# A change to a kernel

A Trainium2 kernel in raw Bass. Each change is traced through the code before it is run; then its result is given, and at the end why.

## The inputs

From the reference program:

~~~python
kernel_name = 'mk_macaron_d1_jaxref_r8_90a7e0'
_drawn_inputs = setup_inputs
def setup_inputs(seed: int=0):
    np.random.seed(seed)
    _w = jnp.asarray
    def _L0_attn_setup():
        import jax, jax.numpy as jnp
        import numpy as np
        N_HEAD = 16
        EPS = 1e-05
        ROPE_BASE = 10000.0
        key = jax.random.key(seed)
        ks = jax.random.split(key, 6)
        B, T, C = (2, 256, 128)
        s = 0.02
        return {'x': jax.random.normal(ks[0], (B, T, C), dtype=jnp.float32), 'wq': jax.random.normal(ks[1], (C, C), dtype=jnp.float32) * s, 'wk': jax.random.normal(ks[2], (C, C), dtype=jnp.float32) * s, 'wv': jax.random.normal(ks[3], (C, C), dtype=jnp.float32) * s, 'wproj': jax.random.normal(ks[4], (C, C), dtype=jnp.float32) * s, 'g_rms': jnp.ones((C // N_HEAD,), dtype=jnp.float32)}
    _L0_attn_in = _L0_attn_setup()
    def _L0_ffn_setup():
        import jax, jax.numpy as jnp
        import numpy as np
        D_MODEL, D_FF, N_EXP = (128, 512, 8)
        key = jax.random.key(seed)
        ks = jax.random.split(key, 8)
        s = lambda fan_in: 1.0 / np.sqrt(fan_in)
        x = jax.random.normal(ks[0], (4, 256, D_MODEL), dtype=jnp.float32)
        Wr = jax.random.uniform(ks[1], (N_EXP, D_MODEL), jnp.float32, -s(D_MODEL), s(D_MODEL))
        br = jax.random.uniform(ks[2], (N_EXP,), jnp.float32, -s(D_MODEL), s(D_MODEL))
        W1 = jax.random.uniform(ks[3], (N_EXP, D_FF, D_MODEL), jnp.float32, -s(D_MODEL), s(D_MODEL))
        b1 = jax.random.uniform(ks[4], (N_EXP, D_FF), jnp.float32, -s(D_MODEL), s(D_MODEL))
        W2 = jax.random.uniform(ks[5], (N_EXP, D_MODEL, D_FF), jnp.float32, -s(D_FF), s(D_FF))
        b2 = jax.random.uniform(ks[6], (N_EXP, D_MODEL), jnp.float32, -s(D_FF), s(D_FF))
        return {'x': x, 'Wr': Wr, 'br': br, 'W1': W1, 'b1': b1, 'W2': W2, 'b2': b2}
    _L0_ffn_in = _L0_ffn_setup()
    _d = {'L0_attn_x': _L0_attn_in['x'], 'L0_attn_wq': _L0_attn_in['wq'], 'L0_attn_wk': _L0_attn_in['wk'], 'L0_attn_wv': _L0_attn_in['wv'], 'L0_attn_wproj': _L0_attn_in['wproj'], 'L0_attn_g_rms': _L0_attn_in['g_rms'], 'L0_ffn_Wr': _L0_ffn_in['Wr'], 'L0_ffn_br': _L0_ffn_in['br'], 'L0_ffn_W1': _L0_ffn_in['W1'], 'L0_ffn_b1': _L0_ffn_in['b1'], 'L0_ffn_W2': _L0_ffn_in['W2'], 'L0_ffn_b2': _L0_ffn_in['b2']}
    _x0 = _d['L0_attn_x']
    _d['L0_attn_x'] = jax.random.normal(jax.random.fold_in(jax.random.key(seed), 1), (16, 256, 128), dtype=_x0.dtype)
    del _x0
    return _d
def setup_inputs(seed=0):
    import zlib
    import numpy as np
    out = dict(_drawn_inputs(seed))
    spreads = {'L0_attn_g_rms': (1.0, 0.6)}
    factors = {'L0_attn_wq': 6.196, 'L0_attn_wk': 8.0, 'L0_attn_wv': 5.443, 'L0_attn_wproj': 5.307}
    for name, (base, spread) in spreads.items():
        noise = np.random.default_rng([zlib.crc32(name.encode()), seed]).standard_normal(out[name].shape)
        drawn = base * np.exp(spread * noise) if base else spread * noise
        out[name] = jnp.asarray(drawn.astype(out[name].dtype))
    for name, factor in factors.items():
        out[name] = (out[name] * factor).astype(out[name].dtype)
    return out
~~~

## The kernel

This version passes the check below. Parts that the changes do not touch are left out, as marked.

~~~python
import concourse.bass as bass
from concourse import mybir
from contextlib import ExitStack
import numpy as np
P = 128
SEQ_TILES = 2
N_SEQ = 16
N_TILES = N_SEQ * SEQ_TILES
T = SEQ_TILES * P
N_HEAD = 16
HD = P // N_HEAD
N_EXP = 8
D_FF = 512
FC = D_FF // P
EPS = 1e-5
S_TILES = N_TILES + N_EXP - 1
CH = 4
N_CHUNK = N_TILES // CH
GH = 4
N_GRP = N_HEAD // GH
R_XS = 7
R_WS = 3
R_YS = 3
LEAD = 5
SPLIT = 3 * HD
R_QK = 8
R_V = 5
MAX_LEAD = 6
QKT_LEAD = 7
FIRST = -20
N_LOT = 1 + N_CHUNK
XN4_LATE = -2
HIGH_AT = {-12: 0, -5: 1}
GATHER_STEP = [-14, -14, -10, -10, -9, -5, -3, -1, -6, -3, -2, 1, 2, 5, 6, 9, 10, 13, 14, 17, 18, 21, 22, 25]
def program(nc, x, wqkvT, wpT, g_rms, wrT, br, w1T, b1, w2T, b2,
            ident, before, ones, expert_rank, tile_start, rope_cos, rope_sin, out):
    F32, F32R, I32, BF16 = mybir.dt.float32, mybir.dt.float32r, mybir.dt.int32, mybir.dt.bfloat16
    ALU, ACT, AX = mybir.AluOpType, mybir.ActivationFunctionType, mybir.AxisListType.X
    ds = bass.ds
    rows = nc.dram_tensor("rows", [N_TILES * P, 2 * P], F32).ap()
    mid = nc.dram_tensor("mid", [S_TILES * P, P], F32).ap()
# ... lines 42 to 44 left out
    with ctx:
        def sb(name, shape, dt=F32):
            return ctx.enter_context(nc.sbuf_tensor(name, shape, dt))
        def pb(name, shape=(P, 512), dt=F32):
            return ctx.enter_context(nc.psum_tensor(name, list(shape), dt))
        def sem(name):
            return ctx.enter_context(nc.semaphore(name))
        XX = sb("XX", [P, N_TILES, 2 * P])
        X, XN = XX[:, :, 0:P], XX[:, :, P:2 * P]
# ... lines 54 to 58 left out
        WrC = Wqkv[:, 2 * P:2 * P + N_EXP]
        Wp = sb("Wp", [P, P + N_EXP])
        WpT = sb("WpT", [P, P])
        Unit = sb("Unit", [P, P])
        Wr = sb("Wr", [P, N_EXP])
        Br = sb("Br", [P, N_EXP])
        I = sb("I", [P, P])
# ... lines 66 to 110 left out
        TokI = sb("TokI", [P, S_TILES], I32)
        Xs = sb("Xs", [P, R_XS, 2 * P])
        Pt = sb("Pt", [P, 2, GH, SEQ_TILES, T])
        XsT = Pt[:, 0, 2, 0, :].rearrange("p (u t) -> p u t", u=2)
        Ws = Pt[:, 1].rearrange("p h c t -> p h (c t)")
        W1 = sb("W1", [P, N_EXP * D_FF])
        Bs = sb("Bs", [P, 2, FC])
        HsT = Pt[:, 0, 0:2].rearrange("p h c (k t) -> p h (c k) t", t=P)
        Ys = Pt[:, 0, 3].rearrange("p c (k t) -> p (c k) t", t=P)
        QkRaw = sb("QkRaw", [P, 2, SEQ_TILES, 2 * P + N_EXP])
        Vg = sb("Vg", [P, R_V, SEQ_TILES, N_GRP, GH * 32 + HD + 1])
# ... lines 122 to 128 left out
        HL = sb("HL", [P, 2, 2, SEQ_TILES, N_HEAD, 4, HD], F32R)
# ... lines 130 to 136 left out
        PS = pb("PS", [P, 8, 512])
# ... lines 138 to 152 left out
        wr_centred = sem("wr_centred")
        wpT_ps = sem("wpT_ps")
        wpT_ready = sem("wpT_ready")
        wpr_ps = sem("wpr_ps")
        wpr_ready = sem("wpr_ready")
        std_ready = sem("std_ready")
        logit_in = sem("logit_in")
# ... lines 160 to 174 left out
        b2_ready = sem("b2_ready")
        xs_in = [sem(f"xs_in{u}") for u in range(R_XS)]
        ws_ready = sem("ws_ready")
        xsT_ps = sem("xsT_ps")
        xsT_ready = sem("xsT_ready")
        bs_ready = sem("bs_ready")
        xb_ready = sem("xb_ready")
# ... lines 182 to 184 left out
        y_ps = sem("y_ps")
        y_ready = sem("y_ready")
        y_kept = [sem(f"y_kept{u}") for u in range(R_YS)]
        y_out = [sem(f"y_out{u}") for u in range(R_YS)]
        mid_in = [sem(f"mid_in{i}") for i in range(N_LOT + 1)]
        lot_stats = sem("lot_stats")
# ... lines 191 to 213 left out
        N_ALL = N_SEQ * N_GRP
        END = N_ALL + 9
        LOT = [None, slice(0, 2), slice(2, CH)] + [slice(CH * c, CH * c + CH) for c in range(1, N_CHUNK)]
        LN = [slice(0, N_TILES)] + LOT[1:] + [slice(0, N_TILES)]
        STATS_AT = {(-15, -4, 1)[c - 1] if c < 4 else 8 * c - 26: c + 2 for c in range(1, N_CHUNK)}
        ROOT_AT = {(-14, -3, 2)[c - 1] if c < 4 else 8 * c - 23: c + 2 for c in range(1, N_CHUNK)}
        POOL_LOTS = 6
        EARLY = 8
        GATHER_AT = {}
        for j in range(EARLY, N_TILES):
            GATHER_AT.setdefault(GATHER_STEP[j - EARLY], []).append(j)
        FILL = {-18: 40, -16: 1, -14: 4, -13: 0, -12: 3, -10: 4, -9: 3, -8: 3, -7: 4, -6: 3, -5: 2, -4: 2, -3: 1, -2: 2, -1: 1}
        def lot(j):
            return 1 if j < 2 else 2 + j // CH if j >= CH else 2
        HIGH, LOW = ((0, slice(0, 3, 2)), (1, slice(0, 2))), ((0, 1), (1, 2))
        def group(m):
            return 0 <= m < N_ALL
        def seq(n, lead):
            b, r = divmod(n + lead, N_GRP)
            return b if r == 0 and 0 <= b < N_SEQ else -1
        def score_bank(m, pair):
            return 4 if pair else 0 if m % 2 and group(m + MAX_LEAD) else 2
        def max_bank(m, pair):
            return 2 * ((m + pair) % 2)
# ... lines 238 to 251 left out
        def count(first, n, u):
            return len([t for t in range(first, n + 1) if t % R_YS == u])
        @block.sync
        def _(sp):
# ... lines 256 to 269 left out
            for g in range(N_GRP):
                for h in range(GH):
                    at = 2 * GH * HD * (g // 2) + 2 * HD * h + HD * (g % 2)
                    sp.dma_start(Wp[at:at + HD, 0:P], wpT[HD * (GH * g + h):HD * (GH * g + h + 1), :]).then_inc(wp_in, 16)
            def experts(k):
                K0 = k * S_TILES
                for c in range(N_CHUNK):
                    a, b = c * CH, (c + 1) * CH
                    sp.wait_ge(xn_ready, N_CHUNK * k + c + 1)
                    sp.dma_start(row_tiles[:, a:b, :], XX[:, a:b, :]).then_inc(rows_out[c], 16)
                if k == 0:
                    for s in range(S_TILES):
                        sp.wait_ge(y_ready, s + 1)
                        sp.dma_start(mid[s * P:(s + 1) * P, :], Ys[:, s % R_YS, :]).then_inc(y_kept[s % R_YS], 16)
            experts(0)
            for b in range(N_SEQ):
# ... lines 286 to 289 left out
            experts(1)
            for u in range(R_YS):
                sp.wait_ge(y_out[u], 16 * count(S_TILES, 2 * S_TILES - 1, u))
        @block.gpsimd
        def _(pool):
            nc.gpsimd.iota(Col[:], [[1, P]], channel_multiplier=0, allow_small_or_imprecise_dtypes=True).then_inc(const_done, 1)
            nc.gpsimd.iota(TileCol[:], [[1, S_TILES]], channel_multiplier=0, allow_small_or_imprecise_dtypes=True).then_inc(const_done, 1)
            nc.gpsimd.iota(FromEnd[:], [[-1, N_TILES]], base=N_TILES, channel_multiplier=0, allow_small_or_imprecise_dtypes=True).then_inc(const_done, 1)
            nc.gpsimd.iota(Row[:], [[0, 1]], channel_multiplier=1, allow_small_or_imprecise_dtypes=True).then_inc(const_done, 1)
            nc.gpsimd.memset(Xs[:], 0.0).then_inc(const_done, 1)
            nc.gpsimd.memset(Smax[:], 0.0).then_inc(const_done, 1)
            nc.gpsimd.memset(HL[:, :, :, :, :, 3, :].rearrange("p u q t h d -> p (u q t h) d").bitcast(F32), 0.0).then_inc(const_done, 1)
# ... lines 302 to 308 left out
            def experts(k):
                K0 = k * S_TILES
                def gather(t):
                    n = K0 + t
                    u = n % R_XS
                    if n >= R_XS:
                        pool.wait_ge(xsT_ps, n - R_XS + 1)
                        pool.wait_ge(y_ready, n - R_XS + 1)
                    pool.indirect_dma_start(
                        Xs[:, u, :], None, rows,
                        bass.IndirectOffsetOnAxis(ap=TokI[:, t:t + 1], axis=0),
                        bounds_check=N_TILES * P - 1, oob_is_err=False).then_inc(xs_in[u], 16)
                def scatter(t):
                    n = K0 + t
                    u = n % R_YS
                    pool.wait_ge(y_ready, n + 1)
                    pool.indirect_dma_start(
                        out, bass.IndirectOffsetOnAxis(ap=TokI[:, t:t + 1], axis=0),
                        Ys[:, u, :], None,
                        bounds_check=N_TILES * P - 1, oob_is_err=False).then_inc(y_out[u], 16)
                pool.wait_ge(tok_ready, k + 1)
                for c in range(N_CHUNK):
                    pool.wait_ge(rows_out[c], 16 * (k + 1))
                for t in range(S_TILES + k * LEAD):
                    if t < S_TILES:
                        gather(t)
                    if k and t >= LEAD:
                        scatter(t - LEAD)
            def fetch(j):
                pool.indirect_dma_start(
                    X[:, j, :], None, mid,
                    bass.IndirectOffsetOnAxis(ap=SlotI[:, j:j + 1], axis=0),
                    bounds_check=S_TILES * P - 1, oob_is_err=False).then_inc(mid_in[lot(j)], 16)
# ... lines 342 to 357 left out
            experts(0)
            for u in range(R_YS):
                pool.wait_ge(y_kept[u], 16 * count(0, S_TILES - 1, u))
            for j in range(EARLY):
# ... lines 362 to 419 left out
            experts(1)
        @block.tensor
        def _(pe):
            def turn_chunk(c, bank):
                for u in range(CH):
                    last = nc.tensor.transpose(PS[:, bank, u * P:(u + 1) * P], X[:, CH * c + u, :], I[:])
                last.then_inc(xnT_ps, 1)
            def logits(c, bank):
                pe.wait_ge(xnT_ready, c + 1)
                for u in range(CH):
                    j = CH * c + u
                    last = nc.tensor.matmul(PS[:, bank, j * N_EXP:(j + 1) * N_EXP],
                                            XnT[:, c % 2, u * P:(u + 1) * P], WrC,
                                            start=True, stop=True)
                last.then_inc(logits_ps, 1)
            def totals(k):
                pe.wait_ge(totals_ready, k + 1)
                tot = Seen[:, N_TILES - 1, :]
                nc.tensor.matmul(PS[:, 3, 0:N_EXP], Before[:], tot, start=True, stop=True)
                nc.tensor.matmul(PS[:, 3, N_EXP:2 * N_EXP], Ones[:], tot, start=True, stop=True).then_inc(counts_ps, 1)
            def invert(k):
                pe.wait_ge(ids_ready, 2 * k + 2)
                for j in range(N_TILES):
                    if j % (N_TILES // 2) == 0:
                        pe.wait_ge(at_col, 2 * k + 2 * j // N_TILES + 1)
                    last = nc.tensor.matmul(PS[:, 3, 0:2 * S_TILES], AtCol[:, j, :],
                                            Ids[:, j, :, :].rearrange("p a t -> p (a t)"),
                                            start=(j == 0), stop=(j == N_TILES - 1))
                last.then_inc(tok_ps, 1)
            def experts(k):
                K0 = k * S_TILES
                def x_transpose(t):
                    n = K0 + t
                    pe.wait_ge(xs_in[n % R_XS], 16 * (n // R_XS + 1))
                    if n >= 2:
                        pe.wait_ge(xsT_ready, n - 1)
                    nc.tensor.transpose(PS[:, n % 2, 0:P], Xs[:, n % R_XS, P:2 * P], I[:]).then_inc(xsT_ps, 1)
                def up(t):
                    n = K0 + t
                    pe.wait_ge(xsT_ready, n + 1)
                    pe.wait_ge(ws_ready, n + 1)
                    if n >= 2:
                        pe.wait_ge(hA_ready, n - 1)
                        pe.wait_ge(hB_ready, n - 1)
                    for c in range(FC):
                        last = nc.tensor.matmul(PS[:, 2 + 2 * (n % 2) + c // 2, (c % 2) * P:(c % 2 + 1) * P],
                                                Ws[:, n % R_WS, c * P:(c + 1) * P], XsT[:, n % 2, :],
                                                start=True, stop=True)
                    last.then_inc(h_ps, 1)
                def down(t):
                    n = K0 + t
                    e = pe.value_load(ExpI[0:1, t:t + 1], min_val=0, max_val=N_EXP - 1)
                    pe.wait_ge(hA_ready, n + 1)
                    pe.wait_ge(hB_ready, n + 1)
                    if n >= 2:
                        pe.wait_ge(y_ready, n - 1)
                    for c in range(FC):
                        last = nc.tensor.matmul(PS[:, 6 + n % 2, 0:P], HsT[:, n % 2, c, :],
                                                W2[:, ds(e * D_FF + c * P, P)], start=(c == 0), stop=(c == FC - 1))
                    last.then_inc(y_ps, 1)
                pe.wait_ge(slots_ready, k + 1)
                x_transpose(0)
                for t in range(S_TILES + 1):
                    if t < S_TILES:
                        up(t)
                    if t + 1 < S_TILES:
                        x_transpose(t + 1)
                    if t >= 1:
                        down(t - 1)
            def fill_const(count):
                for _ in range(count):
                    nc.tensor.matmul(PS[:, 7, :], Col[:], Col[:].unsqueeze(1).to_broadcast([P, 4, P]), start=True, stop=True)
            pe.wait_ge(turn_in, 16 * 2)
            pe.wait_ge(unit_ready, 1)
            nc.tensor.matmul(PS[:, 5, 0:N_EXP], Unit[:], Wr[:], start=True, stop=True).then_inc(wr_sum, 1)
            pe.wait_ge(const_done, 1)
            for c in range(N_CHUNK + 1):
                if c < N_CHUNK:
                    pe.wait_ge(x_in[c], 16)
                    if c >= 2:
                        pe.wait_ge(xnT_ready, c - 1)
                    turn_chunk(c, c % 2)
# ... lines 502 to 506 left out
            pe.wait_ge(b1_in, 16)
            nc.tensor.transpose(PS[:, 4, 0:N_EXP * FC], B1rows[:], I[0:N_EXP * FC, 0:N_EXP * FC]).then_inc(b1_ps, 1)
            fill_const(8)
            totals(0)
# ... lines 511 to 515 left out
            def project_qkv(b, tt):
                if tt == 0:
                    pe.wait_ge(emptied7, use7["turn", N_GRP * b - 17])
                if use6[f"qkv{tt}", b] > 1:
                    pe.wait_ge(emptied6, use6[f"qkv{tt}", b] - 1)
                nc.tensor.matmul(PS[:, 6, 0:3 * P + N_EXP], XnT[:, b % 2, tt * P:(tt + 1) * P], Wqkv[:],
                                 start=True, stop=True).then_inc(filled6, 1)
            def qk_transpose(m):
                b, g = divmod(m, N_GRP)
# ... lines 525 to 531 left out
                for qk in range(2):
                    for tt in range(SEQ_TILES):
                        v = HL[:, u, qk, tt, heads].bitcast(F32).rearrange("p h s d -> p (h s d)")
                        last = nc.tensor.transpose(PS[:, 7, qk * T + tt * P:qk * T + (tt + 1) * P], v, I[:])
                last.then_inc(filled7, 1)
            def max_scores(m, pair):
# ... lines 538 to 545 left out
                for tt in range(SEQ_TILES):
                    for h in (2 * pair, 2 * pair + 1):
                        rows = slice(32 * h, 32 * h + SPLIT)
                        last = nc.tensor.matmul(PS[:, max_bank(m, pair) + h % 2, tt * T:(tt + 1) * T],
                                                QkT[rows, m % R_QK, 0, tt * P:(tt + 1) * P],
                                                QkT[rows, m % R_QK, 1, :], start=True, stop=True)
                last.then_inc(smax_ps, 1)
            def max_transpose(b):
                pe.wait_ge(smax_ready, 2 * N_GRP * (b + 1))
                if not group(N_GRP * b - 2 + MAX_LEAD):
                    pe.wait_ge(emptied7, use7["nmaxT", b] - 1)
                for tt in range(SEQ_TILES):
                    last = nc.tensor.transpose(PS[:, 7, tt * P:(tt + 1) * P], Smax[:, b % 2, tt, :], I[:])
                last.then_inc(filled7, 1)
            def scores(m):
# ... lines 561 to 565 left out
                for c in range(SEQ_TILES):
                    for h in range(GH):
                        rows = slice(32 * h, 32 * h + SPLIT + 1)
                        last = nc.tensor.matmul(PS[:, score_bank(m, h // 2) + h % 2, c * T:(c + 1) * T],
                                                QkT[rows, m % R_QK, 1, c * P:(c + 1) * P],
                                                QkT[rows, m % R_QK, 0, :], start=True, stop=True)
                last.then_inc(score_ps, 1)
            def values(m):
# ... lines 574 to 579 left out
                for c in range(SEQ_TILES):
                    for h in range(GH):
                        at = (GH * 32 + HD + 1) * g + 32 * h - (HD + 1) * (g % 2)
                        last = nc.tensor.matmul(PS[32 * h:32 * h + 32, 6, 0:T], weights[:, c, at:at + 32], Pt[:, m % 2, h, c, :],
                                                start=(m % 2 == 0 and c == 0), stop=(m % 2 == 1 and c == SEQ_TILES - 1))
                if m % 2 == 1:
                    last.then_inc(filled6, 1)
            def y_transpose(b):
                pe.wait_ge(emptied6, use6["yu", 2 * b + 1])
                for tt in range(SEQ_TILES):
                    for p in range(2):
                        at = (2 * tt + p) * P
                        last = nc.tensor.transpose(PS[:, 7, at:at + P], YuT[:, (2 * b + p) % N_GRP, tt * P:(tt + 1) * P], I[:])
                last.then_inc(filled7, 1)
            def turn(n):
                b, c = seq(n, -7), seq(n, 17)
                if b >= 0:
                    pe.wait_ge(emptied7, use7["yb", b])
                    for tt in range(SEQ_TILES):
                        last = nc.tensor.transpose(PS[:, 7, tt * P:(tt + 1) * P], Yn[:, tt, :], I[:])
                if c >= 0:
                    pe.wait_ge(xn_seq, c + 1)
                    for tt in range(SEQ_TILES):
                        last = nc.tensor.transpose(PS[:, 7, T + tt * P:T + (tt + 1) * P], XN[:, SEQ_TILES * c + tt, :], I[:])
                last.then_inc(filled7, 1)
            def project(b):
                pe.wait_ge(emptied7, use7["turn", N_GRP * b + 7])
                if b == 0:
                    pe.wait_ge(wpr_ready, 1)
                for tt in range(SEQ_TILES):
                    last = nc.tensor.matmul(PS[:, 7, tt * (P + N_EXP):(tt + 1) * (P + N_EXP)], YnT[:, tt * P:(tt + 1) * P], Wp[:],
                                            start=True, stop=True)
                last.then_inc(filled7, 1)
            def fill(n):
                for _ in range(FILL.get(n, 0)):
                    nc.tensor.matmul(PS[:, 5, :], AtCol[:, 0, :], AtCol[:, 0:4, :].rearrange("p j d -> p (j d)"),
                                     start=True, stop=True)
            pe.wait_ge(wp_in, 16 * N_HEAD)
            pe.wait_ge(xsT_ready, S_TILES)
            nc.tensor.transpose(PS[:, 1, 0:P], Wp[:, 0:P], I[:]).then_inc(wpT_ps, 1)
            pe.wait_ge(wpT_ready, 1)
            nc.tensor.matmul(PS[:, 1, P:P + N_EXP], WpT[:], WrC, start=True, stop=True).then_inc(wpr_ps, 1)
            for n in range(FIRST, END):
                fill(n)
                if group(n):
                    scores(n)
                if group(n + MAX_LEAD):
                    max_scores(n + MAX_LEAD, 0)
                elif n % N_GRP != 3 and ("yb", seq(n, -5)) in use7:
                    pe.wait_ge(emptied7, use7["yb", seq(n, -5)] - 1)
                if seq(n, -5) >= 0:
                    y_transpose(seq(n, -5))
                if seq(n, 2) >= 0:
                    max_transpose(seq(n, 2))
                if seq(n, -8) >= 0:
                    project(seq(n, -8))
                if ("turn", n) in use7:
                    turn(n)
                if group(n - 1):
                    values(n - 1)
                if group(n + QKT_LEAD) and not group(n - 1):
                    qk_transpose(n + QKT_LEAD)
                if group(n + MAX_LEAD):
                    max_scores(n + MAX_LEAD, 1)
                if group(n + QKT_LEAD) and group(n - 1):
                    qk_transpose(n + QKT_LEAD)
# ... lines 646 to 653 left out
        def _(act):
            def copy(dst, src):
                return nc.scalar.activation(dst, src, ACT.Copy)
            def inverse_deviation(i):
                r = LN[i]
                act.wait_ge(ln_var, i + 1)
                nc.scalar.activation(LnVar[:, r], Var[:, r], ACT.Ln).then_inc(ln_log, 1)
                act.wait_ge(ln_log, i + 1)
                nc.scalar.activation(Rstd[:, r], LnVar[:, r], ACT.Exp, scale=-0.5).then_inc(ln_rstd, 1)
                if 1 <= i <= N_LOT:
                    nc.scalar.activation(Std[:, r], LnVar[:, r], ACT.Exp, scale=0.5).then_inc(std_ready, 1)
            def chunk_copy(c, bank):
                act.wait_ge(xnT_ps, c + 1)
                if c >= 2:
                    act.wait_ge(logits_ps, c - 1)
                copy(XnT[:, c % 2, :], PS[:, bank, :]).then_inc(xnT_ready, 1)
            def normalise_rows(k, c):
                if c == 0:
                    act.wait_ge(ln_shift, k + 1)
                for j in range(CH * c, CH * (c + 1)):
                    last = nc.scalar.activation(XN[:, j, :], X[:, j, :], ACT.Identity,
                                                bias=NegMr[:, j:j + 1], scale=Rstd[:, j:j + 1])
                last.then_inc(xn_ready, 1)
            def ids(k):
                act.wait_ge(at_tile, k + 1)
                act.wait_ge(const_done, 11)
                if k:
                    act.wait_ge(tok_ps, k)
                nc.scalar.activation(Ids[:, :, 1, :], AtTile[:], ACT.Copy, scale=Row[:, 0:1]).then_inc(ids_ready, 1)
            def experts(k):
                K0 = k * S_TILES
                def x_evacuate(t):
                    n = K0 + t
                    act.wait_ge(xsT_ps, n + 1)
                    if n >= 2:
                        act.wait_ge(h_ps, n - 1)
                    copy(XsT[:, n % 2, :], PS[:, n % 2, 0:P]).then_inc(xsT_ready, 1)
                def relu(t):
                    n = K0 + t
                    act.wait_ge(h_ps, n + 1)
                    act.wait_ge(bs_ready, n + 1)
                    if n >= 2:
                        act.wait_ge(y_ps, n - 1)
                    for c in range(2):
                        last = nc.scalar.activation(HsT[:, n % 2, c, :], PS[:, 2 + 2 * (n % 2), c * P:(c + 1) * P],
                                                    ACT.Relu, bias=Bs[:, n % 2, c:c + 1])
                    last.then_inc(hA_ready, 1)
                def w_copy(t):
                    n = K0 + t
                    e = act.value_load(ExpI[0:1, t:t + 1], min_val=0, max_val=N_EXP - 1)
                    if n >= R_WS:
                        act.wait_ge(h_ps, n - R_WS + 1)
                    copy(Ws[:, n % R_WS, :], W1[:, ds(e * D_FF, D_FF)]).then_inc(ws_ready, 1)
                act.wait_ge(slots_ready, k + 1)
                act.wait_ge(w_in, 16 * 8)
                for t in range(R_WS):
                    w_copy(t)
                x_evacuate(0)
                for t in range(S_TILES):
                    relu(t)
                    if t + 1 < S_TILES:
                        x_evacuate(t + 1)
                    if t + R_WS < S_TILES:
                        w_copy(t + R_WS)
            nc.scalar.preload_act_table_set("natural_log_exp_and_others")
            for c in range(N_CHUNK):
                if c == N_CHUNK // 2:
                    inverse_deviation(0)
                chunk_copy(c, c % 2)
                if c > N_CHUNK // 2:
                    normalise_rows(0, c - N_CHUNK // 2 - 1)
            act.wait_ge(b1_ps, 1)
            copy(B1T[:], PS[:, 4, 0:N_EXP * FC]).then_inc(b1_ready, 1)
            for c in range(N_CHUNK // 2 - 1, N_CHUNK):
                normalise_rows(0, c)
            ids(0)
            experts(0)
            act.wait_ge(wpT_ps, 1)
            copy(WpT[:], PS[:, 1, 0:P]).then_inc(wpT_ready, 1)
            inverse_deviation(1)
            inverse_deviation(2)
            def exps(m, pair):
                if pair == 0:
                    act.wait_ge(score_ps, m + 1)
                nc.scalar.activation(Pt[:, m % 2, 2 * pair:2 * pair + 2, :, :].rearrange("p h c t -> p (h c t)"),
                                     PS[:, score_bank(m, pair):score_bank(m, pair) + 2, :].rearrange("p h t -> p (h t)"),
                                     ACT.Exp, bias=1.0).then_inc(exp_ready, 1)
            def yu_copy(j):
                b = j // 2
                act.wait_ge(filled6, use6["yu", j])
                if b >= 2:
                    act.wait_ge(filled7, use7["yb", b - 2])
                copy(YuT[:, j % N_GRP, :], PS[:, 6, 0:T]).then_inc(emptied6, 1)
            def max_copy(b):
                act.wait_ge(filled7, use7["nmaxT", b])
                if b >= 2:
                    act.wait_ge(score_ps, N_GRP * (b - 1))
                nc.scalar.activation(NmaxT[:, b % 2, :], PS[:, 7, 0:T], ACT.Copy, bias=-1.0, scale=-1.0).then_inc(emptied7, 1)
            def turn_copy(n):
                b, c = seq(n, -7), seq(n, 17)
                act.wait_ge(filled7, use7["turn", n])
                if b >= 0:
                    last = copy(YnT[:], PS[:, 7, 0:T])
                if c >= 0:
                    if c >= 2:
                        act.wait_ge(filled6, use6["qkv1", c - 2])
                    last = copy(XnT[:, c % 2, 0:T], PS[:, 7, T:2 * T])
                last.then_inc(emptied7, 1)
            def qkv_copy(b, tt):
# ... lines 763 to 770 left out
                nc.scalar.activation(Sq[:, b % 2, :, tt, :], qk, ACT.Square)
                copy(QkRaw[:, b % 2, tt, :], PS[:, 6, 0:2 * P + N_EXP])
                copy(Vg[:, b % R_V, tt, :, 0:GH * 32].rearrange("p k (h r) -> p k h r", r=32)[:, :, :, 0:HD],
                     PS[:, 6, 2 * P + N_EXP:3 * P + N_EXP].rearrange("p (k h d) -> p k h d", k=N_GRP, d=HD)).then_inc(emptied6, 1)
            def qkT_copy(m):
                act.wait_ge(filled7, use7["qkT", m])
                if m >= R_QK:
                    act.wait_ge(score_ps, m - R_QK + 1)
                copy(QkT[:, m % R_QK].rearrange("p q t -> p (q t)"), PS[:, 7, :]).then_inc(emptied7, 1)
            def inverse_root(b):
                u = b % 2
                act.wait_ge(ss_ready, b + 1)
                if b >= 2:
                    act.wait_ge(rn_ready, b - 1)
                nc.scalar.activation(Rr[:, u], Ss[:, u], ACT.Ln).then_inc(ln_ready, 1)
                act.wait_ge(ln_ready, b + 1)
                nc.scalar.activation(Rr[:, u], Rr[:, u], ACT.Exp, scale=-0.5).then_inc(rr_ready, 1)
            def high(b):
                u, n = b % 2, SEQ_TILES * N_HEAD
                act.wait_ge(rn_ready, b + 1)
                for qk, slots in HIGH:
                    hl = HL[:, u, qk].rearrange("p t h s d -> p (t h) s d")
                    last = copy(hl[:, :, slots, :], Rn[:, u, n * qk:n * qk + n].unsqueeze(2).to_broadcast([P, n, 2, HD]))
                last.then_inc(hi_ready, 1)
            for n in range(FIRST, END):
# ... lines 796 to 821 left out
            experts(1)
        @block.vector
        def _(dve):
            def link(ins):
                links[0] += 1
                ins.then_inc(step_done, 1)
                dve.wait_ge(step_done, links[0])
            links = [0]
            tt_, ts_ = nc.vector.tensor_tensor, nc.vector.tensor_scalar
            def stats(r, done):
                for j in range(r.start, r.stop):
                    last = nc.vector.bn_stats(St[:, j, :], X[:, j, :])
                last.then_inc(done, 1)
            def layernorm(i):
                r = LN[i]
                if 1 <= i <= N_LOT:
                    dve.wait_ge(lot_stats, i)
                else:
                    dve.wait_ge(stats_done, N_CHUNK + (N_SEQ if i else 0))
                tt_(Mean[:, r], St[:, r, 1], St[:, r, 4], ALU.add)
                tt_(Dm[:, r], St[:, r, 1], St[:, r, 4], ALU.subtract)
                link(tt_(Var[:, r], St[:, r, 2], St[:, r, 5], ALU.add))
                ts_(Mean[:, r], Mean[:, r], 0.5, None, ALU.mult)
                link(tt_(Dm[:, r], Dm[:, r], Dm[:, r], ALU.mult))
                link(nc.vector.scalar_tensor_tensor(out=Var[:, r], in0=Dm[:, r], scalar=P / 4.0, in1=Var[:, r],
                                                    op0=ALU.mult, op1=ALU.add))
                ts_(Var[:, r], Var[:, r], 1.0 / P, EPS, ALU.mult, ALU.add).then_inc(ln_var, 1)
            def row_shift(k):
                dve.wait_ge(ln_rstd, (N_LOT + 1) * k + 1)
                nc.vector.scalar_tensor_tensor(out=NegMr[:], in0=Mean[:], scalar=-1.0, in1=Rstd[:],
                                               op0=ALU.mult, op1=ALU.mult).then_inc(ln_shift, 1)
            def route(k):
# ... lines 854 to 864 left out
                link(tt_(Lg[:], Lg[:], over_tiles(Br[:]), ALU.add))
                link(nc.vector.tensor_reduce(Mx[:], Lg[:], AX, ALU.max))
                link(tt_(Hot[:], Lg[:], over_experts(Mx[:]), ALU.is_ge))
                link(tt_(Lg[:], Hot[:], over_tiles(Rank[:]), ALU.mult))
                link(nc.vector.tensor_reduce(Mx[:], Lg[:], AX, ALU.max))
                link(tt_(Hot[:], over_tiles(Rank[:]), over_experts(Mx[:]), ALU.is_equal))
                for e in range(N_EXP):
                    last = nc.vector.tensor_tensor_scan(Seen[:, :, e], OneCol[:], Hot[:, :, e], 0.0, ALU.mult, ALU.add)
                last.then_inc(totals_ready, 1)
                dve.wait_ge(counts_ps, k + 1)
                link(ts_(PadI[:], PS[:, 3, N_EXP:2 * N_EXP], float(P - 1), None, ALU.add))
                shift = P.bit_length() - 1
                link(ts_(PadI[:], PadI[:], shift, shift, ALU.logical_shift_right, ALU.logical_shift_left))
                link(nc.vector.tensor_copy(Pad[:], PadI[:]))
                link(nc.vector.tensor_tensor_scan(End[:], OneCol[:, 0:N_EXP], Pad[:], 0.0, ALU.mult, ALU.add))
                link(nc.vector.scalar_tensor_tensor(out=Base[:], in0=End[:], scalar=-1.0, in1=Pad[:],
                                                    op0=ALU.add, op1=ALU.subtract))
                link(tt_(Base[:], Base[:], PS[:, 3, 0:N_EXP], ALU.add))
                link(tt_(Seen[:], Seen[:], over_tiles(Base[:]), ALU.add))
                link(tt_(Seen[:], Seen[:], Hot[:], ALU.mult))
                link(nc.vector.tensor_reduce(SlotF[:], Seen[:], AX, ALU.add))
                link(nc.vector.tensor_copy(SlotI[:], SlotF[:]))
                ts_(Mod[:], SlotI[:], P - 1, None, ALU.bitwise_and)
                link(ts_(Div[:], SlotI[:], P.bit_length() - 1, None, ALU.logical_shift_right))
                nc.vector.tensor_copy(ModF[:], Mod[:])
                dve.wait_ge(const_done, 11)
                link(nc.vector.tensor_copy(DivF[:], Div[:]))
                if k:
                    dve.wait_ge(ids_ready, 2 * k)
# ... lines 894 to 904 left out
                link(tt_(ExpC[:], End[0:1, :].unsqueeze(1).to_broadcast(shape_t),
                         Start[:].unsqueeze(2).to_broadcast(shape_t), ALU.is_le))
                link(nc.vector.tensor_reduce(ExpF[:], ExpC[:], AX, ALU.add))
                ts_(ExpI[:], ExpF[:], float(N_EXP - 1), None, ALU.min).then_inc(slots_ready, 1)
                if k == 0:
# ... lines 910 to 913 left out
                dve.wait_ge(tok_ps, k + 1)
                link(nc.vector.tensor_copy(TokLo[:], PS[:, 3, S_TILES:2 * S_TILES]))
                link(nc.vector.scalar_tensor_tensor(out=TokF[:], in0=PS[:, 3, 0:S_TILES], scalar=-float(P), in1=TokLo[:],
                                                    op0=ALU.mult, op1=ALU.add))
                ts_(TokI[:], TokF[:], float(N_TILES * P), None, ALU.add).then_inc(tok_ready, 1)
            def experts(k):
                K0 = k * S_TILES
                def load(t):
                    n = K0 + t
                    e = dve.value_load(ExpI[0:1, t:t + 1], min_val=0, max_val=N_EXP - 1)
                    if n >= 2:
                        dve.wait_ge(hA_ready, n - 1)
                        dve.wait_ge(hB_ready, n - 1)
                    nc.vector.tensor_copy(Bs[:, n % 2, :], B1T[:, ds(e * FC, FC)]).then_inc(bs_ready, 1)
                    dve.wait_ge(xs_in[n % R_XS], 16 * (n // R_XS + 1))
                    xs = Xs[:, n % R_XS, 0:P]
                    tt_(xs, xs, B2[:, ds(e * P, P)], ALU.add).then_inc(xb_ready, 1)
                def relu(t):
                    n = K0 + t
                    dve.wait_ge(h_ps, n + 1)
                    dve.wait_ge(bs_ready, n + 1)
                    if n >= 2:
                        dve.wait_ge(y_ps, n - 1)
                    for c in range(2, FC):
                        last = ts_(HsT[:, n % 2, c, :], PS[:, 3 + 2 * (n % 2), (c - 2) * P:(c - 1) * P],
                                   Bs[:, n % 2, c:c + 1], 0.0, ALU.add, ALU.max)
                    last.then_inc(hB_ready, 1)
                def output(t):
                    n = K0 + t
                    dve.wait_ge(y_ps, n + 1)
                    dve.wait_ge(xb_ready, n + 1)
                    if n >= R_YS:
                        if n - R_YS < S_TILES:
                            dve.wait_ge(y_kept[n % R_YS], 16 * count(0, n - R_YS, n % R_YS))
                        else:
                            dve.wait_ge(y_out[n % R_YS], 16 * count(S_TILES, n - R_YS, n % R_YS))
                    nc.vector.scalar_tensor_tensor(out=Ys[:, n % R_YS, :], in0=PS[:, 6 + n % 2, 0:P], scalar=0.5,
                                                   in1=Xs[:, n % R_XS, 0:P],
                                                   op0=ALU.mult, op1=ALU.add).then_inc(y_ready, 1)
                load(0)
                for t in range(S_TILES + 1):
                    if t < S_TILES:
                        relu(t)
                    if t + 1 < S_TILES:
                        load(t + 1)
                    if t >= 1:
                        output(t - 1)
            def reload(i):
                dve.wait_ge(mid_in[i], 16 * (LOT[i].stop - LOT[i].start))
                stats(LOT[i], lot_stats)
            nc.vector.memset(Unit[:], 1.0).then_inc(unit_ready, 1)
            link(nc.vector.memset(OneCol[:], 1.0))
            dve.wait_ge(turn_in, 16 * 2)
            dve.wait_ge(wr_sum, 1)
            nc.vector.scalar_tensor_tensor(out=WrC, in0=PS[:, 5, 0:N_EXP], scalar=-1.0 / P, in1=Wr[:],
                                           op0=ALU.mult, op1=ALU.add).then_inc(wr_centred, 1)
            for c in range(N_CHUNK):
                dve.wait_ge(x_in[c], 16)
                stats(slice(CH * c, CH * c + CH), stats_done)
            layernorm(0)
            row_shift(0)
            route(0)
            experts(0)
            half = HD // 2
            for qk in range(2):
                scale = HD ** -0.5 if qk == 0 else 1.0
                for a, c in ((0, half), (half, 0)):
                    wide = [P, SEQ_TILES, half]
                    g_same = G8[:, a:a + half].unsqueeze(1).to_broadcast(wide)
                    g_swap = G8[:, c:c + half].unsqueeze(1).to_broadcast(wide)
                    nc.vector.scalar_tensor_tensor(out=RopeA[:, :, qk, a:a + half], in0=Cos[:, :, a:a + half],
                                                   scalar=scale, in1=g_same, op0=ALU.mult, op1=ALU.mult)
                    last = nc.vector.scalar_tensor_tensor(out=RopeB[:, :, qk, a:a + half], in0=Sin[:, :, a:a + half],
                                                          scalar=scale, in1=g_swap, op0=ALU.mult, op1=ALU.mult)
            last.then_inc(tables_ready, 1)
            dve.wait_ge(tables_ready, 1)
            dve.wait_ge(wpr_ps, 1)
            nc.vector.tensor_copy(Wp[:, P:P + N_EXP], PS[:, 1, P:P + N_EXP]).then_inc(wpr_ready, 1)
            reload(1)
            layernorm(1)
            def xn(b):
                dve.wait_ge(ln_rstd, lot(SEQ_TILES * b) + 1)
                for j in range(SEQ_TILES * b, SEQ_TILES * (b + 1)):
                    last = ts_(XN[:, j, :], X[:, j, :], Mean[:, j:j + 1], Rstd[:, j:j + 1],
                               ALU.subtract, ALU.mult)
                last.then_inc(xn_seq, 1)
            def sums(b):
                u = b % 2
                dve.wait_ge(emptied6, use6["qkv1", b])
                if b >= 2:
                    dve.wait_ge(rr_ready, b - 1)
                nc.vector.tensor_reduce(Ss[:, u], Sq[:, u].rearrange("p q t (h d) -> p (q t h) d", d=HD),
                                        AX, ALU.add).then_inc(ss_sum, 1)
                dve.wait_ge(ss_sum, b + 1)
                ts_(Ss[:, u], Ss[:, u], 1.0 / HD, EPS, ALU.mult, ALU.add).then_inc(ss_ready, 1)
            def normalise(b):
                u = b % 2
                dve.wait_ge(rr_ready, b + 1)
                dve.wait_ge(rot_ready, SEQ_TILES * (b + 1))
                if b >= 2:
                    dve.wait_ge(hl_ready, b - 1)
                n = SEQ_TILES * 2 * N_HEAD
                tt_(Rn[:, u], Rot[:, u].rearrange("p q t (h d) -> p (q t h) d", d=HD),
                    Rr[:, u].unsqueeze(2).to_broadcast([P, n, HD]), ALU.mult).then_inc(rn_ready, 1)
            def low(b):
                u, n = b % 2, SEQ_TILES * N_HEAD
                dve.wait_ge(hi_ready, b + 1)
                for qk, lo in LOW:
                    hl = HL[:, u, qk].rearrange("p t h s d -> p (t h) s d")
                    last = tt_(hl[:, :, lo, :], Rn[:, u, n * qk:n * qk + n], hl[:, :, 0, :].bitcast(F32), ALU.subtract)
                last.then_inc(hl_ready, 1)
            def maxima(m, pair):
                b, g = divmod(m, N_GRP)
                dve.wait_ge(smax_ps, 2 * m + pair + 1)
                if b >= 2:
                    dve.wait_ge(filled7, use7["nmaxT", b - 2])
                at = 64 * pair + g
                nc.vector.tensor_reduce(Smax[:, b % 2, :, at:at + 33:32].rearrange("p t h -> p h t"),
                                        PS[:, max_bank(m, pair):max_bank(m, pair) + 2, :].rearrange("p h (t s) -> p h t s", s=T),
                                        AX, ALU.max).then_inc(smax_ready, 1)
            def y_normalise(b):
                dve.wait_ge(filled7, use7["yb", b])
                yb = PS[:, 7, :].rearrange("p (n r) -> p n r", r=32)[:, :, 0:2 * (HD + 1)].rearrange("p n (j r) -> p n j r", j=2)
                nc.vector.reciprocal(Rden[:], yb[:, :, :, HD]).then_inc(rden_ready, 1)
                dve.wait_ge(rden_ready, b + 1)
                if b >= 1:
                    dve.wait_ge(filled7, use7["turn", N_GRP * (b - 1) + 7])
                tt_(Yn[:].rearrange("p t (n j d) -> p (t n) j d", j=2, d=HD), yb[:, :, :, 0:HD],
                    Rden[:].unsqueeze(3).to_broadcast([P, SEQ_TILES * N_HEAD // 2, 2, HD]), ALU.mult)\
                    .then_inc(emptied7, 1)
            def residual(b):
                dve.wait_ge(filled7, use7["proj", b])
                xs = X[:, SEQ_TILES * b:SEQ_TILES * (b + 1), :]
                ps = PS[:, 7, 0:SEQ_TILES * (P + N_EXP)].rearrange("p (t d) -> p t d", d=P + N_EXP)
                lg = Lg[:, SEQ_TILES * b:SEQ_TILES * (b + 1), :]
                dve.wait_ge(logit_in, b + 1)
                tt_(xs, ps[:, :, 0:P], xs, ALU.add)
                tt_(lg, ps[:, :, P:P + N_EXP], lg, ALU.add).then_inc(emptied7, 1)
                dve.wait_ge(emptied7, use7["proj", b])
                stats(slice(SEQ_TILES * b, SEQ_TILES * b + SEQ_TILES), stats_done)
# ... lines 1054 to 1085 left out
def kernel(**inputs):
    import concourse.bacc as bacc
    from concourse.bass_utils import run_bass_kernel_spmd
    def lay(a):
        return np.ascontiguousarray(a)
# ... lines 1091 to 1093 left out
    def bf16(v):
        import ml_dtypes
        return v.astype(ml_dtypes.bfloat16).astype(np.float32).reshape(SEQ_TILES, P, HD // 2).transpose(1, 0, 2)
    cos, sin = bf16(np.cos(freqs)), bf16(np.sin(freqs))
    row = np.arange(P)
    arrays = {
# ... lines 1100 to 1112 left out
        "expert_rank": np.tile(N_EXP - np.arange(N_EXP, dtype=np.float32), (P, 1)),
# ... lines 1114 to 1118 left out
    args = [nc.dram_tensor(n, v.shape, mybir.dt.from_np(v.dtype), kind="ExternalInput").ap() for n, v in arrays.items()]
    out = nc.dram_tensor("out", (N_TILES * P, P), mybir.dt.float32, kind="ExternalOutput").ap()
# ... lines 1121 to 1124 left out
~~~

## The check

Each version is built for the chip and then run in the instruction-level simulator with its race detector on. The run must end, and the outputs must be finite and agree with the reference within bounds. A version can fail by a data race, a semaphore race, a deadlock, NaN or inf, wrong values, a read of memory that it has not written, or a refusal by the build. The simulator fills memory that was never written with NaN and refuses most reads of bytes that still belong to an earlier tile. The race detector takes semaphore waits and drains, with what follows from them, as order. Queue order serves between TensorE's matmuls and transposes, except in the row-tile case below; on another engine it does not order a compute instruction's write after an earlier compute instruction's read, whatever the distance. It also counts as data races, when nothing orders them, two engines on one PSUM bank and 32-partition quadrant, reads included; two matmuls from different row tiles of one tiling mode into one bank and quadrant; and two Pool instructions in which different Q7 cores both read or both write the same 16 partitions, the cores being counted from each operand's start partition. A wait on an engine's compute instruction covers its earlier compute instructions. Most reads of SBUF or PSUM bytes last written under another tensor's name are refused, padding included.

## Change 1, to the kernel above

~~~diff
--- before.py
+++ after.py
@@ -451,9 +451,9 @@
                 def x_transpose(t):
                     n = K0 + t
                     pe.wait_ge(xs_in[n % R_XS], 16 * (n // R_XS + 1))
-                    if n >= 2:
-                        pe.wait_ge(xsT_ready, n - 1)
-                    nc.tensor.transpose(PS[:, n % 2, 0:P], Xs[:, n % R_XS, P:2 * P], I[:]).then_inc(xsT_ps, 1)
+                    if n >= 1:
+                        pe.wait_ge(xsT_ready, n)
+                    nc.tensor.transpose(PS[:, 0, 0:P], Xs[:, n % R_XS, P:2 * P], I[:]).then_inc(xsT_ps, 1)
                 def up(t):
                     n = K0 + t
                     pe.wait_ge(xsT_ready, n + 1)
@@ -471,10 +471,10 @@
                     e = pe.value_load(ExpI[0:1, t:t + 1], min_val=0, max_val=N_EXP - 1)
                     pe.wait_ge(hA_ready, n + 1)
                     pe.wait_ge(hB_ready, n + 1)
-                    if n >= 2:
-                        pe.wait_ge(y_ready, n - 1)
+                    if n >= 1:
+                        pe.wait_ge(y_ready, n)
                     for c in range(FC):
-                        last = nc.tensor.matmul(PS[:, 6 + n % 2, 0:P], HsT[:, n % 2, c, :],
+                        last = nc.tensor.matmul(PS[:, 1, 0:P], HsT[:, n % 2, c, :],
                                                 W2[:, ds(e * D_FF + c * P, P)], start=(c == 0), stop=(c == FC - 1))
                     last.then_inc(y_ps, 1)
                 pe.wait_ge(slots_ready, k + 1)
@@ -687,7 +687,7 @@
                     act.wait_ge(xsT_ps, n + 1)
                     if n >= 2:
                         act.wait_ge(h_ps, n - 1)
-                    copy(XsT[:, n % 2, :], PS[:, n % 2, 0:P]).then_inc(xsT_ready, 1)
+                    copy(XsT[:, n % 2, :], PS[:, 0, 0:P]).then_inc(xsT_ready, 1)
                 def relu(t):
                     n = K0 + t
                     act.wait_ge(h_ps, n + 1)
@@ -947,7 +947,7 @@
                             dve.wait_ge(y_kept[n % R_YS], 16 * count(0, n - R_YS, n % R_YS))
                         else:
                             dve.wait_ge(y_out[n % R_YS], 16 * count(S_TILES, n - R_YS, n % R_YS))
-                    nc.vector.scalar_tensor_tensor(out=Ys[:, n % R_YS, :], in0=PS[:, 6 + n % 2, 0:P], scalar=0.5,
+                    nc.vector.scalar_tensor_tensor(out=Ys[:, n % R_YS, :], in0=PS[:, 1, 0:P], scalar=0.5,
                                                    in1=Xs[:, n % R_XS, 0:P],
                                                    op0=ALU.mult, op1=ALU.add).then_inc(y_ready, 1)
                 load(0)
~~~

### Trace

1. The diff, in order.
- `x_transpose`: the output moves from bank `n % 2` to bank 0, and the wait becomes `xsT_ready >= n` for n >= 1.
- `down`: the output moves from bank `6 + n % 2` to bank 1, and the wait becomes `y_ready >= n` for n >= 1.
- `x_evacuate`: the ScalarE read moves to bank 0.
- `output`: the VectorE read moves to bank 1.
- Sizes, increments and SBUF slots (XsT, HsT, Ys, Xs) stay as they were.

2. Bank 0 inside `experts`. PE order is `x_transpose(0)`, then per t: `up(t)`, `x_transpose(t+1)`, `down(t-1)`.
- n=0: no wait.
- n=1: waits `xsT_ready >= 1`, posted by the copy of tile 0 out of bank 0. `up(0)` has already waited for that same value.
- n=20: waits for 20, so the copy of tile 19 is done.
- n=38: waits for 38.
- ScalarE reads bank 0 for tile n only after `act.wait_ge(xsT_ps, n + 1)`. Writer and reader therefore alternate, with a semaphore in each direction. No other instruction in the loop touches bank 0, since `up` writes banks 2 to 5.

3. Bank 1 inside `experts`.
- `down(0)`: no `y_ready` wait.
- `down(1)`: waits `y_ready >= 1`, so `output(0)` has read bank 1.
- `down(20)`: waits for 20.
- `down(38)`: waits for 38, so `output(37)` is done.
- `output` waits `dve.wait_ge(y_ps, n + 1)`.

The pair alternates as well. The four matmuls of one tile use `start=(c == 0)`, which clears the bank's bits. No second group is open in bank 1, because the x transposes are in bank 0. The accumulation holds.

4. Can the tighter waits lock up? `down(t-1)` at PE trip t wants `output(t-2)`. On VectorE that sits in trip t-1, after `relu(t-1)` and `load(t)`.
- `relu(t-1)` needs `h_ps >= t`, from `up(t-1)`, issued in an earlier PE trip. It also needs `y_ps >= t-2`, which is `down(t-3)`.
- `load(t)` needs the relus of tile t-2 and a gather. That gather's own waits are for `xsT_ps` and `y_ready` values from seven tiles back.
- `output(t-2)` needs `y_ps >= t-1`, from `down(t-2)`, issued a trip earlier. It also needs `y_kept` or `y_out` of a tile three back, which SP or Pool drains once `y_ready` is posted.

Every dependency points backward, so there is no cycle. For k=1 the first n is 39. `x_transpose(0)` waits `xsT_ready >= 39` and `down(0)` waits `y_ready >= 39`. Both are totals that pass 0 completes.

5. Entry to pass 0. Banks 0 and 1 last held the `turn_chunk` results of chunks 6 and 7.
- `chunk_copy` reads them and posts `xnT_ready`.
- `logits(c, bank)` waits `xnT_ready >= c + 1`, up to 8 for the last chunk.
- The logits calls and their bank are among the left-out lines (502 to 506). `pe.wait_ge(slots_ready, k + 1)` comes after VectorE's route, which depends on those logits through `totals_ready`.

Bank 0 at n=0 and bank 1 at the first `down` are thus free of earlier readers as far as the printed lines show.

6. Entry to pass 1. The attention loop used banks 0 to 3 for maxima and 0, 2 and 4 for scores. `slots_ready >= 2` is posted by the second route, after the last residual. That residual depends on `project`, then the Y transposes, then `values`, which consumes the exponentials. The maxima are earlier in VectorE's own queue, and the `slots_ready` increment covers earlier VectorE instructions. Moving the first x tile from bank 1 to bank 0, and the first y tile from bank 7 to bank 1, meets no outstanding reader.

7. Exit from pass 0, the remaining neighbour of the moved banks. After its experts, PE executes:
`pe.wait_ge(wp_in, 16 * N_HEAD)`
`pe.wait_ge(xsT_ready, S_TILES)`
`nc.tensor.transpose(PS[:, 1, 0:P], Wp[:, 0:P], I[:]).then_inc(wpT_ps, 1)`

This writes bank 1, columns 0 to 127, on all partitions. The question is who last used bank 1 and whether these waits cover that user.
- Before the change, bank 1 held odd x tiles, the last being n=37. Its reader was ScalarE's evacuation, and `xsT_ready >= 39` covered it.
- After the change, bank 1 holds y of n=38, written by `down(38)` and read by VectorE's `output(38)`. That read posts `y_ready` = 39.

8. Does anything before the Wp transpose imply `y_ready >= 39`?
- `wp_in` comes from SP loads that SP issues before `experts(0)`. It says nothing about y.
- `xsT_ready >= 39` is met when ScalarE has copied x tile 38, before `up(38)` even runs.
- `down(38)` waited only for `y_ready >= 38`, together with `hA_ready` and `hB_ready` of 39. Those relus precede `output(38)` on VectorE.
- `output(38)` cannot start until `y_ps >= 39`, the completion of `down(38)`. The very next PE work in the printed code is this transpose, whose two waits are already satisfied.

So PE writes bank 1 while VectorE is due to read the same columns, with nothing between them. TensorE queue order covers only `down(38)` before the transpose. The Trainium skill's PSUM page says that a TensorE write and a VectorE read of one bank and quadrant must be kept apart by a semaphore, since the chip does not arbitrate. The bytes overlap as well, so y of tile 38 could be replaced by the transpose of Wp.

9. Could an unseen line help? Lines 511 to 515 sit between `totals(0)` and the helper definitions, and the `experts(0)` call must be there. A `y_ready >= 39` wait after it is not printed. The old banks 6 and 7 did not need one: `project_qkv` for b=0 waits on `emptied7` for `turn(-17)`. That turn needs `xn_seq`, which VectorE posts after its own experts. Nothing printed orders the Wp transpose against `output(38)`.

10. Following the same lines on, ScalarE's `copy(WpT[:], PS[:, 1, 0:P])` waits only for `wpT_ps`. It is likewise unordered with `output(38)`'s read of bank 1, a second conflict from the same cause. The later write of `PS[:, 1, P:P + N_EXP]` waits for `wpT_ready`, which does not cover VectorE either. VectorE's copy of that result comes after `output(38)` in its queue and waits `wpr_ps`, so it adds nothing new.

11. Weighing. The loop itself is sound with one bank for x and one for y, and no cycle appears. The fault lies at the end of pass 0. The Wp transpose into bank 1 is guarded by `xsT_ready`, while the bank's last reader is now `output(38)`, guarded by `y_ready`. The missing order exists on every schedule, and wrong values would only follow from it. The forecast is a data race on PSUM bank 1 between TensorE and VectorE.

Verdict before the run: it fails with a data race (chance of passing: 4 in 100).

### Result

The version failed with a data race.

~~~text
PsumBankConflict: PSUM bank conflict (core 0): DVE READ(PS) and the earlier PE WRITE(PS) both use PSUM bank 1, partitions 0-31, and nothing orders them: the earlier instruction is PE instruction #494 and engine DVE is only synchronized with PE instructions through #493.
Prior Instruction I-3560 :  PE Matmult wait:S[xsT_ready]>=39 out=[dt.float32@PS_set+512:[[4096, 128], [1, 128]]] in=[dt.float32@I_set:[[128, 128], [1, 128]], dt.float32@Wp_set:[[136, 128], [1, 128]]] start_tensor_calc=True stop_tensor_calc=True is_transpose=True tile_size=(128, 128) tile_position=(0, 0)  update:S[wpT_ps]++1
Current Instruction I-12761 : DVE TensorScalarPtr wait:S[y_kept2]>=192 out=[dt.float32@Pt_set+1792:[[4096, 128], [1, 128]]] in=[dt.float32@PS_set+512:[[4096, 128], [1, 128]], 0.5, dt.float32@Xs_set+768:[[1792, 128], [1, 128]]] op0=AluOpType.mult reverse0=False op1=AluOpType.add reverse1=False apply_transpose=False is_tensor_scalar_addr=False is_scalar_tensor_tensor=True is_tensor_tensor_scan=False negate_second_output=False  update:S[y_ready]++1
~~~

## Trying a fix

Steps 7 and 8 found it. PE #494 is the Wp transpose, `xsT_ready>=39`; the DVE read, `y_kept2>=192` (16 × 12), is `output(38)`; both use `PS_set+512`, bank 1. The bank's guard must become `y_ready >= S_TILES`; `up(38)` already waits for `xsT_ready >= 39`.

~~~diff
--- before.py
+++ after.py
@@ -616,5 +616,5 @@
                                      start=True, stop=True)
             pe.wait_ge(wp_in, 16 * N_HEAD)
-            pe.wait_ge(xsT_ready, S_TILES)
+            pe.wait_ge(y_ready, S_TILES)
             nc.tensor.transpose(PS[:, 1, 0:P], Wp[:, 0:P], I[:]).then_inc(wpT_ps, 1)
             pe.wait_ge(wpT_ready, 1)
~~~

`output(38)` posts the 39th `y_ready`, so the transpose now follows every pass 0 read of bank 1, and ScalarE's `WpT` copy follows through `wpT_ps`. `output(38)` needs only `down(38)`, a gather and SP's store of tile 35, none of which waits for this transpose, so no cycle appears. Increments of pass 1 come after this wait. The remaining risk is a conflict at the left-out lines that the first one hid. Chance of passing: 92 in 100.

The patched version passed the check.

The run confirms that the wait for the 39th `y_ready` orders the transpose after `output(38)`; no other conflict showed in the simulator, and the patched version was not run on a chip. The patch cures the fault. It gives up the overlap of the transpose with that last read. "must become" is too strong: the transpose, its matmul and their two copies could also sit in bank 0, whose last reader `xsT_ready` covers.

## Why change 1 failed

The rule comes from the check and the message: two engines on one PSUM bank and quadrant need an order. In the passing kernel bank 1 last held an odd x tile, which the wait on `xsT_ready` covered, and the last y tile lay in bank 6. A chip would be exposed too: the Trainium skill's PSUM page says that the hardware does not arbitrate and that colliding reads mostly get wrong data, and here y's own bytes can be overwritten.

The trace in hindsight. The forecast was right, by the true cause. Step 8 decided it.

Step 5 is false in "depends on those logits through `totals_ready`". VectorE itself posts `totals_ready` for PE, and route's wait on the logits is likely in left-out lines. The step's argument rests on left-out lines, the logits calls (502 to 506) among them. By the printed lines, the wait on `xs_in` already puts the first x transpose after the chunk copies, through `rows_out` and `xn_ready`.

Step 6 leans on partly omitted `values` and on the second `route` call, which is left out. It is also wrong that scores use only banks 0, 2 and 4: `score_bank(m, h // 2) + h % 2` reaches banks 0 to 5, bank 1 among them. Step 8 places all the relus on VectorE, but those that post `hA_ready` run on ScalarE; this does not change its conclusion. Step 9 left open a hidden wait in lines 511 to 515. The message settles that none helps, since VectorE and the transpose are unordered.

Step 10's second conflict, ScalarE's read of bank 1 against `output(38)`, is likely real but was not reported.

To carry over. When a change moves a PSUM tile to another bank, find the users of that bank and quadrant on other engines before, in and after the loop, and check that some chain of waits orders each of them with the tile's writes and reads. A wait that covered the bank's old last reader need not cover the new one.
